# Attention, two MLP stages and a gathered adapter with layer norm

A Trainium2 kernel in Tile, and a series of changes to it. Each change is traced through the code, then its result is given.

The kernel processes B = 4 batches with T = V = 512, so NT = NV = 4; HID gives NH = 16 and HB = 4, and the 3·HB tiles of `m1` and `m2` fill the twelve `w` slots exactly. Per batch it loads `x` rows, transposes them on TensorE, projects queries, keys and values, takes a row softmax and applies the output projection, with the next batch's `qkv` written ahead of the current batch's `attend`. Two MLP loops follow, each accumulating four `acc` banks over 16 hidden blocks while the next block's `hidden` is computed ahead; the second adds `x` through identity matmuls, clamps, and interleaves the previous batch's adapter as a generator. Matmuls write eight PSUM banks, split between tags `acc` and `mm`, and VectorE and ScalarE evacuate them. All tiles come from tagged slot pools, and the dependencies between a tile's writes, reads and release order the engines and DMA queues.

## The inputs

The reference program's inputs, by name, type and shape:

~~~text
x: float32 [4, 512, 512]
itok_B_17_1546: int32 [4]
itok_B_1_2: int32 [4]
_lenS: int32 [4]
L0_cond_Wq: float32 [512, 512]
L0_cond_Wk: float32 [512, 512]
L0_cond_Wv: float32 [512, 512]
L0_cond_Wp: float32 [512, 512]
L0_cond_bp: float32 [512]
L0_cond_cW1: float32 [512, 2048]
L0_cond_cb1: float32 [2048]
L0_cond_cW2: float32 [2048, 512]
L0_cond_cb2: float32 [512]
L0_cond_mW1: float32 [1024, 2048]
L0_cond_mb1: float32 [2048]
L0_cond_mW2: float32 [2048, 512]
L0_cond_mb2: float32 [512]
L1_cond_W_down: float32 [3, 512, 256]
L1_cond_b_down: float32 [3, 256]
L1_cond_W_up: float32 [3, 256, 512]
L1_cond_b_up: float32 [3, 512]
L1_cond_ln_w: float32 [3, 512]
L1_cond_ln_b: float32 [3, 512]
~~~

## The kernel

This version passes the check below.

~~~python
from contextlib import ExitStack
import concourse.bass as bass
import concourse.tile as tile
from concourse import mybir
from concourse.masks import make_identity
from concourse._compat import with_exitstack
F32 = mybir.dt.float32
I32 = mybir.dt.int32
AF = mybir.ActivationFunctionType
ALU = mybir.AluOpType
AX = mybir.AxisListType
PSUM = bass.MemoryType.PSUM
@with_exitstack
def kernel_body(
    ctx: ExitStack,
    tc: tile.TileContext,
    x: bass.AP,
    codes: bass.AP,
    stream: bass.AP,
    Wq: bass.AP,
    Wk: bass.AP,
    Wv: bass.AP,
    Wp: bass.AP,
    bp: bass.AP,
    cW1: bass.AP,
    cb1: bass.AP,
    cW2: bass.AP,
    cb2: bass.AP,
    mW1: bass.AP,
    mb1: bass.AP,
    mW2: bass.AP,
    mb2: bass.AP,
    W_down: bass.AP,
    b_down: bass.AP,
    W_up: bass.AP,
    b_up: bass.AP,
    ln_w: bass.AP,
    ln_b: bass.AP,
    out: bass.AP,
):
    nc = tc.nc
    B, T, V = x.shape
    HID = cW1.shape[1]
    E, _, BN = W_down.shape
    P = 128
    NT = T // P
    NV = V // P
    NH = HID // P
    HB = NH // 4
    NB = BN // P
    SCALE = float(V) ** -0.5
    EPS = 1e-5
    const = ctx.enter_context(tc.tile_pool(name="const", bufs=1))
    wpool = ctx.enter_context(tc.tile_pool(name="weights", bufs=12))
    apool = ctx.enter_context(tc.tile_pool(name="acts", bufs=10))
    xpool = ctx.enter_context(tc.tile_pool(name="xin", bufs=4))
    rpool = ctx.enter_context(tc.tile_pool(name="rows", bufs=6))
    hpool = ctx.enter_context(tc.tile_pool(name="hid", bufs=3))
    small = ctx.enter_context(tc.tile_pool(name="small", bufs=4))
    ps_acc = ctx.enter_context(tc.tile_pool(name="ps_acc", bufs=4, space=PSUM))
    ps_mm = ctx.enter_context(tc.tile_pool(name="ps_mm", bufs=4, space=PSUM))
    def act(name):
        return apool.tile([P, 4, 512], F32, tag="act", name=name)
    def acc_bank(name):
        return ps_acc.tile([P, 512], F32, tag="acc", name=name)
    def mm_bank(name):
        return ps_mm.tile([P, 512], F32, tag="mm", name=name)
    def weight(eng, src, name):
        w = wpool.tile([P, 4, 512], F32, tag="w", name=name)
        eng.dma_start(out=w, in_=src.rearrange("(c p) n -> p c n", p=P))
        return w
    def load_x(b, what):
        rows = []
        for t in range(NT):
            xn = xpool.tile([P, V], F32, tag="x", name=f"x{what}_{b}_{t}")
            nc.sync.dma_start(out=xn, in_=x[b, t * P : (t + 1) * P, :])
            rows.append(xn)
        return rows
    evacs = [0]
    def evacuate(dst, src):
        evacs[0] += 1
        if evacs[0] % 2:
            nc.vector.tensor_copy(dst, src)
        else:
            nc.scalar.copy(dst, src)
    ident = const.tile([P, P], F32, name="ident")
    make_identity(nc, ident)
    x_rows = load_x(0, "a")
    wq = weight(nc.scalar, Wq, "wq")
    wk = weight(nc.scalar, Wk, "wk")
    wv = weight(nc.scalar, Wv, "wv")
    wp = weight(nc.scalar, Wp, "wp")
    bias_src = (bp, cb1, cb2, mb1, mb2)
    counts = [v.shape[0] // P for v in bias_src]
    nbias = sum(counts)
    bias_rows = const.tile([nbias, P], F32, name="bias_rows")
    at = 0
    for v, n in zip(bias_src, counts):
        nc.scalar.dma_start(
            out=bias_rows[at : at + n, :], in_=v.rearrange("(c p) -> c p", p=P)
        )
        at += n
    bias_ps = mm_bank("bias_ps")
    nc.tensor.transpose(bias_ps[:, :nbias], bias_rows, ident[:nbias, :nbias])
    bias = const.tile([P, nbias], F32, name="bias")
    nc.vector.tensor_copy(bias, bias_ps[:, :nbias])
    starts = [sum(counts[:i]) for i in range(len(counts))]
    bp_c, cb1_c, cb2_c, mb1_c, mb2_c = (
        bias[:, s : s + n] for s, n in zip(starts, counts)
    )
    pos_i = const.tile([P, NV], I32, name="pos_i")
    nc.gpsimd.iota(pos_i, pattern=[[P, NV]], base=0, channel_multiplier=1)
    pos = const.tile([P, NV], F32, name="pos")
    nc.vector.tensor_copy(pos, pos_i)
    code_i = const.tile([P, B], I32, name="code_i")
    nc.scalar.dma_start(out=code_i, in_=codes.partition_broadcast(P))
    code = const.tile([P, B], F32, name="code")
    nc.vector.tensor_copy(code, code_i)
    target = const.tile([P, B, NV], F32, name="target")
    for b in range(B):
        nc.vector.tensor_scalar(target[:, b, :], pos, code[:, b : b + 1], None, ALU.is_equal)
        nc.vector.tensor_add(target[:, b, :], target[:, b, :], cb2_c)
    str_i = const.tile([P, B], I32, name="str_i")
    nc.scalar.dma_start(out=str_i, in_=stream.partition_broadcast(P))
    ex = const.tile([P, B], F32, name="ex")
    nc.vector.tensor_copy(ex, str_i)
    wrap = const.tile([P, B], F32, name="wrap")
    nc.vector.tensor_scalar(wrap, ex, 0.0, float(E), ALU.is_lt, ALU.mult)
    nc.vector.tensor_add(ex, ex, wrap)
    nc.vector.tensor_scalar(ex, ex, 0.0, float(E - 1), ALU.max, ALU.min)
    ex_v = const.tile([P, B], F32, name="ex_v")
    nc.vector.tensor_scalar(ex_v, ex, float(V), None, ALU.mult)
    ex_bn = const.tile([P, B], F32, name="ex_bn")
    nc.vector.tensor_scalar(ex_bn, ex, float(BN), None, ALU.mult)
    idx_e = const.tile([P, B], I32, name="idx_e")
    nc.vector.tensor_copy(idx_e, ex)
    idx_d = const.tile([P, B, NV], I32, name="idx_d")
    idx_u = const.tile([P, B, NB], I32, name="idx_u")
    for b in range(B):
        nc.vector.tensor_scalar(idx_d[:, b, :], pos, ex_v[:, b : b + 1], None, ALU.add)
        nc.vector.tensor_scalar(idx_u[:, b, :], pos[:, :NB], ex_bn[:, b : b + 1], None, ALU.add)
    eps = const.tile([P, 1], F32, name="eps")
    nc.vector.memset(eps, EPS)
    c1, c2 = [], []
    for j in range(HB):
        cols = slice(j * 512, (j + 1) * 512)
        c1.append([weight(nc.gpsimd, cW1[:, cols], f"c1_{j}")])
        c2.append(weight(nc.gpsimd, cW2[cols, :], f"c2_{j}"))
    def project(w, src, dst):
        for d in range(NV):
            ps = acc_bank("proj")
            for c in range(NV):
                nc.tensor.matmul(
                    ps,
                    lhsT=w[:, c, d * P : (d + 1) * P],
                    rhs=src[:, c, :],
                    start=(c == 0),
                    stop=(c == NV - 1),
                )
            evacuate(dst[:, d, :], ps)
    def qkv(b, rows):
        xT = act(f"xT_{b}")
        for d in range(NV):
            ps = mm_bank("xT_ps")
            for t in range(NT):
                nc.tensor.transpose(
                    ps[:, t * P : (t + 1) * P], rows[t][:, d * P : (d + 1) * P], ident
                )
            evacuate(xT[:, d, :], ps)
        q = act(f"q_{b}")
        project(wq, xT, q)
        k = act(f"k_{b}")
        project(wk, xT, k)
        v = act(f"v_{b}")
        for t in range(NT):
            ps = acc_bank("v_ps")
            for c in range(NV):
                nc.tensor.matmul(
                    ps,
                    lhsT=xT[:, c, t * P : (t + 1) * P],
                    rhs=wv[:, c, :],
                    start=(c == 0),
                    stop=(c == NV - 1),
                )
            evacuate(v[:, t, :], ps)
        return q, k, v
    def softmax(b, q, k):
        rows = []
        for t in range(NT):
            ps = mm_bank("scores")
            for c in range(NV):
                nc.tensor.matmul(
                    ps,
                    lhsT=q[:, c, t * P : (t + 1) * P],
                    rhs=k[:, c, :],
                    start=(c == 0),
                    stop=(c == NV - 1),
                )
            top = small.tile([P, 1], F32, name="top")
            nc.vector.tensor_reduce(top, ps, AX.X, ALU.max)
            low = small.tile([P, 1], F32, name="low")
            nc.vector.tensor_scalar(low, top, -SCALE, None, ALU.mult)
            p = rpool.tile([P, T], F32, tag="row", name=f"p_{b}_{t}")
            total = small.tile([P, 1], F32, name="total")
            nc.scalar.activation(p, ps, AF.Exp, bias=low, scale=SCALE, accum_out=total)
            inv = small.tile([P, 1], F32, name="inv")
            nc.vector.reciprocal(inv, total)
            nc.vector.tensor_scalar(p, p, inv, None, ALU.mult)
            rows.append(p)
        return rows
    def attend(b, rows, v):
        pT = act(f"pT_{b}")
        for s in range(NT):
            ps = mm_bank("pT_ps")
            for t in range(NT):
                nc.tensor.transpose(
                    ps[:, t * P : (t + 1) * P], rows[t][:, s * P : (s + 1) * P], ident
                )
            evacuate(pT[:, s, :], ps)
        pre = act(f"pre_{b}")
        project(v, pT, pre)
        attn = act(f"attn_{b}")
        for d in range(NV):
            ps = acc_bank("attn_ps")
            for c in range(NV):
                nc.tensor.matmul(
                    ps,
                    lhsT=wp[:, c, d * P : (d + 1) * P],
                    rhs=pre[:, c, :],
                    start=(c == 0),
                    stop=(c == NV - 1),
                )
            nc.vector.tensor_scalar(attn[:, d, :], ps, bp_c[:, d : d + 1], None, ALU.add)
        return attn
    attn = []
    q, k, v = qkv(0, x_rows)
    for b in range(B):
        if b + 1 < B:
            x_rows = load_x(b + 1, "a")
        p_rows = softmax(b, q, k)
        v_b = v
        if b + 1 < B:
            q, k, v = qkv(b + 1, x_rows)
        attn.append(attend(b, p_rows, v_b))
    def hidden(w1, cb, srcs, b, h, name):
        ps = mm_bank(f"{name}_ps")
        j, r = divmod(h, 4)
        steps = [(w, s, c) for w, s in zip(w1[j], srcs) for c in range(NV)]
        for i, (w, s, c) in enumerate(steps):
            nc.tensor.matmul(
                ps,
                lhsT=w[:, c, r * P : (r + 1) * P],
                rhs=s[:, c, :],
                start=(i == 0),
                stop=(i == len(steps) - 1),
            )
        hT = hpool.tile([P, T], F32, tag="h", name=f"{name}_{b}_{h}")
        nc.scalar.activation(hT, ps, AF.Gelu, bias=cb[:, h : h + 1])
        return hT
    def gather_out(accs, w2, h, hT, stop):
        j, r = divmod(h, 4)
        for d in range(NV):
            nc.tensor.matmul(
                accs[d],
                lhsT=w2[j][:, r, d * P : (d + 1) * P],
                rhs=hT,
                start=(h == 0),
                stop=stop and h == NH - 1,
            )
    cms = []
    steps = [(b, h) for b in range(B) for h in range(NH)]
    ahead = hidden(c1, cb1_c, (attn[0],), 0, 0, "c")
    for i, (b, h) in enumerate(steps):
        hT = ahead
        if i + 1 < len(steps):
            nb, nh = steps[i + 1]
            ahead = hidden(c1, cb1_c, (attn[nb],), nb, nh, "c")
        if h == 0:
            accs = [acc_bank(f"cacc_{d}") for d in range(NV)]
        gather_out(accs, c2, h, hT, True)
        if h == NH - 1:
            cms_b = act(f"cms_{b}")
            for d in range(NV):
                nc.vector.tensor_scalar(
                    cms_b[:, d, :], accs[d], target[:, b, d : d + 1], None, ALU.add
                )
            cms.append(cms_b)
    m1, m2 = [], []
    for j in range(HB):
        cols = slice(j * 512, (j + 1) * 512)
        m1.append(
            [
                weight(nc.gpsimd, mW1[:V, cols], f"m1a_{j}"),
                weight(nc.gpsimd, mW1[V:, cols], f"m1b_{j}"),
            ]
        )
        m2.append(weight(nc.gpsimd, mW2[cols, :], f"m2_{j}"))
    wd_rows = W_down.rearrange("e h k -> (e h) k")
    wu_rows = W_up.rearrange("e k h -> (e k) h")
    bd_rows = b_down.rearrange("e (k o) -> (e k) o", o=1)
    def gathered(dst, rows, idx):
        nc.gpsimd.indirect_dma_start(
            out=dst,
            out_offset=None,
            in_=rows,
            in_offset=bass.IndirectOffsetOnAxis(ap=idx, axis=0),
        )
    def load_adapter(b):
        w = act(f"adw_{b}").rearrange("p c n -> p (c n)")
        wd = w[:, : NV * BN].rearrange("p (c n) -> p c n", c=NV)
        wu = w[:, NV * BN : NV * BN + NB * V].rearrange("p (c n) -> p c n", c=NB)
        bd = small.tile([P, NB], F32, name="bd")
        for c in range(NV):
            gathered(wd[:, c, :], wd_rows, idx_d[:, b, c : c + 1])
        for c in range(NB):
            gathered(wu[:, c, :], wu_rows, idx_u[:, b, c : c + 1])
            gathered(bd[:, c : c + 1], bd_rows, idx_u[:, b, c : c + 1])
        aff = act(f"aff_{b}")
        for i, rows in enumerate((b_up, ln_w, ln_b)):
            gathered(aff[:, i, :], rows, idx_e[:, b : b + 1])
        return wd, wu, bd, aff
    def down(b, y, wd, bd):
        g = act(f"g_{b}")
        for n in range(NB):
            ps = mm_bank("down_ps")
            for c in range(NV):
                nc.tensor.matmul(
                    ps,
                    lhsT=wd[:, c, n * P : (n + 1) * P],
                    rhs=y[:, c, :],
                    start=(c == 0),
                    stop=(c == NV - 1),
                )
            nc.scalar.activation(g[:, n, :], ps, AF.Gelu, bias=bd[:, n : n + 1])
        return g
    def up(b, t, y, g, wu, aff, mv):
        tok = slice(t * P, (t + 1) * P)
        ps = mm_bank("up_ps")
        for n in range(NB):
            nc.tensor.matmul(ps, lhsT=g[:, n, tok], rhs=wu[:, n, :], start=(n == 0), stop=False)
        for c in range(NV):
            nc.tensor.matmul(
                ps[:, c * P : (c + 1) * P],
                lhsT=y[:, c, tok],
                rhs=ident,
                start=False,
                stop=(c == NV - 1),
            )
        h = rpool.tile([P, V], F32, tag="row", name=f"res_{b}_{t}")
        nc.vector.tensor_add(h, ps, aff[:, 0, :])
        stats = small.tile([P, 6], F32, name="stats")
        nc.vector.bn_stats(stats, h)
        nc.vector.bn_aggr(mv[:, t, :], stats)
        return h
    def normalise(b, rows, aff, mv):
        rstd = small.tile([P, NT], F32, name="rstd")
        nc.scalar.activation(rstd, mv[:, :, 1], AF.Sqrt, bias=eps)
        nc.vector.reciprocal(rstd, rstd)
        for t in range(NT):
            h = rows[t]
            nc.vector.tensor_scalar(
                h, h, mv[:, t, 0:1], rstd[:, t : t + 1], ALU.subtract, ALU.mult
            )
            nc.vector.tensor_mul(h, h, aff[:, 1, :])
            nc.vector.tensor_add(h, h, aff[:, 2, :])
            nc.sync.dma_start(out=out[b, t * P : (t + 1) * P, :], in_=h)
    def adapter(b, y, wd, wu, bd, aff):
        g = down(b, y, wd, bd)
        yield
        mv = small.tile([P, NT, 2], F32, name="mv")
        rows = []
        for t in range(NT):
            rows.append(up(b, t, y, g, wu, aff, mv))
            yield
        normalise(b, rows, aff, mv)
    pending = iter(())
    ahead = hidden(m1, mb1_c, (attn[0], cms[0]), 0, 0, "m")
    for i, (b, h) in enumerate(steps):
        hT = ahead
        if i + 1 < len(steps):
            nb, nh = steps[i + 1]
            ahead = hidden(m1, mb1_c, (attn[nb], cms[nb]), nb, nh, "m")
        next(pending, None)
        if h == 0:
            accs = [acc_bank(f"macc_{d}") for d in range(NV)]
            x_rows = load_x(b, "m")
        gather_out(accs, m2, h, hT, False)
        if h == 8:
            ad = load_adapter(b)
        if h == NH - 1:
            y = cms[b]
            for d in range(NV):
                for t in range(NT):
                    nc.tensor.matmul(
                        accs[d][:, t * P : (t + 1) * P],
                        lhsT=x_rows[t][:, d * P : (d + 1) * P],
                        rhs=ident,
                        start=False,
                        stop=(t == NT - 1),
                    )
                nc.vector.scalar_tensor_tensor(
                    y[:, d, :], accs[d], mb2_c[:, d : d + 1], y[:, d, :], ALU.add, ALU.add
                )
                nc.vector.tensor_scalar(y[:, d, :], y[:, d, :], 0.0, 1.0, ALU.max, ALU.min)
            pending = adapter(b, y, *ad)
    for _ in pending:
        pass
_INS = [
    "x",
    "itok_B_17_1546",
    "itok_B_1_2",
    "L0_cond_Wq",
    "L0_cond_Wk",
    "L0_cond_Wv",
    "L0_cond_Wp",
    "L0_cond_bp",
    "L0_cond_cW1",
    "L0_cond_cb1",
    "L0_cond_cW2",
    "L0_cond_cb2",
    "L0_cond_mW1",
    "L0_cond_mb1",
    "L0_cond_mW2",
    "L0_cond_mb2",
    "L1_cond_W_down",
    "L1_cond_b_down",
    "L1_cond_W_up",
    "L1_cond_b_up",
    "L1_cond_ln_w",
    "L1_cond_ln_b",
]
def kernel(**inputs):
    import numpy as np
    import concourse.bacc as bacc
    from concourse.bass_utils import run_bass_kernel_spmd
    nc = bacc.Bacc("TRN2", target_bir_lowering=False, num_devices=1)
    arrays, args = {}, []
    for name in _INS:
        a = np.ascontiguousarray(inputs[name])
        arrays[f"in_{name}"] = a
        args.append(
            nc.dram_tensor(
                f"in_{name}", a.shape, mybir.dt.from_np(a.dtype), kind="ExternalInput"
            ).ap()
        )
    out = nc.dram_tensor("out_0", tuple(inputs["x"].shape), F32, kind="ExternalOutput").ap()
    with tile.TileContext(nc) as tc:
        kernel_body(tc, *args, out)
    r = run_bass_kernel_spmd(nc, [arrays], core_ids=[0])
    return r.results[0]["out_0"]
~~~

## The check

Each version is built for the chip and then run in the instruction-level simulator with its race detector on. The run must end, and the outputs must be finite and agree with the reference within bounds. A version can fail by a data race (a PSUM bank conflict among them), a semaphore race, a deadlock, NaN or inf, wrong values, a read of memory that it has not written, or a refusal by the build. The simulator fills memory that was never written with NaN and refuses most reads of bytes that still belong to an earlier tile. Tile gives a tile its slot at its first write; tiles of one tag take their slots in the order in which the code first writes them, while other ready work may be reordered; a deadlock over slots is found when the kernel is built.

## Change 1, to the kernel above

~~~diff
--- before.py
+++ after.py
@@ -53,8 +53,8 @@
     const = ctx.enter_context(tc.tile_pool(name="const", bufs=1))
     wpool = ctx.enter_context(tc.tile_pool(name="weights", bufs=12))
     apool = ctx.enter_context(tc.tile_pool(name="acts", bufs=10))
-    xpool = ctx.enter_context(tc.tile_pool(name="xin", bufs=4))
-    rpool = ctx.enter_context(tc.tile_pool(name="rows", bufs=6))
+    xpool = ctx.enter_context(tc.tile_pool(name="xin", bufs=6))
+    rpool = ctx.enter_context(tc.tile_pool(name="rows", bufs=5))
     hpool = ctx.enter_context(tc.tile_pool(name="hid", bufs=3))
     small = ctx.enter_context(tc.tile_pool(name="small", bufs=4))
     ps_acc = ctx.enter_context(tc.tile_pool(name="ps_acc", bufs=4, space=PSUM))
@@ -85,18 +85,44 @@
             nc.scalar.copy(dst, src)
     ident = const.tile([P, P], F32, name="ident")
     make_identity(nc, ident)
+    wq = weight(nc.sync, Wq, "wq")
+    wk = weight(nc.scalar, Wk, "wk")
     x_rows = load_x(0, "a")
-    wq = weight(nc.scalar, Wq, "wq")
-    wk = weight(nc.scalar, Wk, "wk")
     wv = weight(nc.scalar, Wv, "wv")
-    wp = weight(nc.scalar, Wp, "wp")
+    wp = weight(nc.sync, Wp, "wp")
+    def transposed(w, name):
+        wT = act(name)
+        for d in range(NV):
+            ps = mm_bank("wT_ps")
+            for c in range(NV):
+                nc.tensor.transpose(
+                    ps[:, c * P : (c + 1) * P], w[:, c, d * P : (d + 1) * P], ident
+                )
+            evacuate(wT[:, d, :], ps)
+        return wT
+    def product(aT, b, name):
+        out = wpool.tile([P, 4, 512], F32, tag="w", name=name)
+        for i in range(NV):
+            ps = acc_bank("prod_ps")
+            for c in range(NV):
+                nc.tensor.matmul(
+                    ps,
+                    lhsT=aT[:, c, i * P : (i + 1) * P],
+                    rhs=b[:, c, :],
+                    start=(c == 0),
+                    stop=(c == NV - 1),
+                )
+            evacuate(out[:, i, :], ps)
+        return out
+    w_qk = product(transposed(wq, "wqT"), transposed(wk, "wkT"), "w_qk")
+    w_vp = product(transposed(wv, "wvT"), wp, "w_vp")
     bias_src = (bp, cb1, cb2, mb1, mb2)
     counts = [v.shape[0] // P for v in bias_src]
     nbias = sum(counts)
     bias_rows = const.tile([nbias, P], F32, name="bias_rows")
     at = 0
     for v, n in zip(bias_src, counts):
-        nc.scalar.dma_start(
+        nc.gpsimd.dma_start(
             out=bias_rows[at : at + n, :], in_=v.rearrange("(c p) -> c p", p=P)
         )
         at += n
@@ -113,7 +139,7 @@
     pos = const.tile([P, NV], F32, name="pos")
     nc.vector.tensor_copy(pos, pos_i)
     code_i = const.tile([P, B], I32, name="code_i")
-    nc.scalar.dma_start(out=code_i, in_=codes.partition_broadcast(P))
+    nc.gpsimd.dma_start(out=code_i, in_=codes.partition_broadcast(P))
     code = const.tile([P, B], F32, name="code")
     nc.vector.tensor_copy(code, code_i)
     target = const.tile([P, B, NV], F32, name="target")
@@ -121,7 +147,7 @@
         nc.vector.tensor_scalar(target[:, b, :], pos, code[:, b : b + 1], None, ALU.is_equal)
         nc.vector.tensor_add(target[:, b, :], target[:, b, :], cb2_c)
     str_i = const.tile([P, B], I32, name="str_i")
-    nc.scalar.dma_start(out=str_i, in_=stream.partition_broadcast(P))
+    nc.gpsimd.dma_start(out=str_i, in_=stream.partition_broadcast(P))
     ex = const.tile([P, B], F32, name="ex")
     nc.vector.tensor_copy(ex, str_i)
     wrap = const.tile([P, B], F32, name="wrap")
@@ -158,7 +184,7 @@
                     stop=(c == NV - 1),
                 )
             evacuate(dst[:, d, :], ps)
-    def qkv(b, rows):
+    def transposed_x(b, rows):
         xT = act(f"xT_{b}")
         for d in range(NV):
             ps = mm_bank("xT_ps")
@@ -167,23 +193,11 @@
                     ps[:, t * P : (t + 1) * P], rows[t][:, d * P : (d + 1) * P], ident
                 )
             evacuate(xT[:, d, :], ps)
-        q = act(f"q_{b}")
-        project(wq, xT, q)
-        k = act(f"k_{b}")
-        project(wk, xT, k)
-        v = act(f"v_{b}")
-        for t in range(NT):
-            ps = acc_bank("v_ps")
-            for c in range(NV):
-                nc.tensor.matmul(
-                    ps,
-                    lhsT=xT[:, c, t * P : (t + 1) * P],
-                    rhs=wv[:, c, :],
-                    start=(c == 0),
-                    stop=(c == NV - 1),
-                )
-            evacuate(v[:, t, :], ps)
-        return q, k, v
+        return xT
+    def queries(b, xT):
+        u = act(f"u_{b}")
+        project(w_qk, xT, u)
+        return u
     def softmax(b, q, k):
         rows = []
         for t in range(NT):
@@ -208,7 +222,7 @@
             nc.vector.tensor_scalar(p, p, inv, None, ALU.mult)
             rows.append(p)
         return rows
-    def attend(b, rows, v):
+    def attend(b, rows, x_rows):
         pT = act(f"pT_{b}")
         for s in range(NT):
             ps = mm_bank("pT_ps")
@@ -217,31 +231,43 @@
                     ps[:, t * P : (t + 1) * P], rows[t][:, s * P : (s + 1) * P], ident
                 )
             evacuate(pT[:, s, :], ps)
-        pre = act(f"pre_{b}")
-        project(v, pT, pre)
+        mix = act(f"mix_{b}")
+        for d in range(NV):
+            ps = acc_bank("mix_ps")
+            for s in range(NT):
+                nc.tensor.matmul(
+                    ps,
+                    lhsT=x_rows[s][:, d * P : (d + 1) * P],
+                    rhs=pT[:, s, :],
+                    start=(s == 0),
+                    stop=(s == NT - 1),
+                )
+            evacuate(mix[:, d, :], ps)
         attn = act(f"attn_{b}")
         for d in range(NV):
             ps = acc_bank("attn_ps")
             for c in range(NV):
                 nc.tensor.matmul(
                     ps,
-                    lhsT=wp[:, c, d * P : (d + 1) * P],
-                    rhs=pre[:, c, :],
+                    lhsT=w_vp[:, c, d * P : (d + 1) * P],
+                    rhs=mix[:, c, :],
                     start=(c == 0),
                     stop=(c == NV - 1),
                 )
             nc.vector.tensor_scalar(attn[:, d, :], ps, bp_c[:, d : d + 1], None, ALU.add)
         return attn
     attn = []
-    q, k, v = qkv(0, x_rows)
+    xT = transposed_x(0, x_rows)
+    u = queries(0, xT)
     for b in range(B):
+        rows_b = x_rows
         if b + 1 < B:
             x_rows = load_x(b + 1, "a")
-        p_rows = softmax(b, q, k)
-        v_b = v
+        p_rows = softmax(b, u, xT)
         if b + 1 < B:
-            q, k, v = qkv(b + 1, x_rows)
-        attn.append(attend(b, p_rows, v_b))
+            xT = transposed_x(b + 1, x_rows)
+            u = queries(b + 1, xT)
+        attn.append(attend(b, p_rows, rows_b))
     def hidden(w1, cb, srcs, b, h, name):
         ps = mm_bank(f"{name}_ps")
         j, r = divmod(h, 4)
~~~

The change folds `Wq` with `Wk` and `Wv` with `Wp` into new tiles `w_qk` and `w_vp`, attends over `x_rows` directly, and resizes `xin` to 6 and `rows` to 5. Two things are to be checked: whether `w_qk` and `w_vp` multiply out to the original scores and projection, and whether six `xin` slots suffice for `load_x(b + 1, "a")` while `attend` still needs batch `b`'s rows.

`product` accumulates `aT[:, c, i * P : (i + 1) * P]` as `lhsT` against `b[:, c, :]`, which is aT.T @ b. From `wqT` and `wkT` this is Wq·Wkᵀ, so the scores are x·Wq·Wkᵀ·xᵀ; from `wvT` and `wp` it is Wv·Wp, applied to p·x. Both are the original products regrouped.

`load_x(0, "a")` takes four of the six `x` slots, and the last readers of those rows are the `mix_ps` matmuls of `attend(0, ...)`, through `rows_b`. `load_x(1, "a")` puts rows 0 and 1 in the two free slots, and row 2 waits. `transposed_x(1, x_rows)` stands before that `attend`. Each of its four `xT_ps` tiles opens with the t = 0 transpose, which row 0 permits, and none can pass t = 2. They hold all four `mm` slots.

`pT_ps` of `attend(0, ...)` waits for an `mm` slot. Without it there is no `pT`, no `mix_ps` matmul and no release of a batch 0 row, so row 2 never loads. The circle is closed and the build deadlocks.

Verdict: it deadlocks.

Result: the version deadlocked.

~~~text
DeadlockException: Deadlock detected!
Tile xa_1_2_351 (needed by I-352, InstDMACopy from kernel.py::76) is waiting for a slot of tag 'x' of pool 'xin' (bufs=6); all of that tag's slots are held by xa_0_0_91, xa_0_1_93, xa_0_2_95, xa_0_3_97, xa_1_0_347, xa_1_1_349.
Tile m2_0_1805 (needed by I-1806, InstDMACopy from kernel.py::70) is waiting for a slot of tag 'w' of pool 'weights' (bufs=12); all of that tag's slots are held by c1_0_281, c1_1_285, c1_2_289, c1_3_293, c2_0_283, c2_1_287, c2_2_291, c2_3_295, m1a_0_1801, m1b_0_1803, w_qk_153, w_vp_203.
Tile pT_ps_466 (needed by I-467, InstMatmult from kernel.py::230) is waiting for a slot of tag 'mm' of pool 'ps_mm' (bufs=4); all of that tag's slots are held by xT_ps_416, xT_ps_422, xT_ps_428, xT_ps_434.
[cut]
~~~

## Change 2, to the kernel above

~~~diff
--- before.py
+++ after.py
@@ -53,9 +53,9 @@
     const = ctx.enter_context(tc.tile_pool(name="const", bufs=1))
     wpool = ctx.enter_context(tc.tile_pool(name="weights", bufs=12))
     apool = ctx.enter_context(tc.tile_pool(name="acts", bufs=10))
-    xpool = ctx.enter_context(tc.tile_pool(name="xin", bufs=4))
-    rpool = ctx.enter_context(tc.tile_pool(name="rows", bufs=6))
-    hpool = ctx.enter_context(tc.tile_pool(name="hid", bufs=3))
+    xpool = ctx.enter_context(tc.tile_pool(name="xin", bufs=8))
+    rpool = ctx.enter_context(tc.tile_pool(name="rows", bufs=4))
+    hpool = ctx.enter_context(tc.tile_pool(name="hid", bufs=2))
     small = ctx.enter_context(tc.tile_pool(name="small", bufs=4))
     ps_acc = ctx.enter_context(tc.tile_pool(name="ps_acc", bufs=4, space=PSUM))
     ps_mm = ctx.enter_context(tc.tile_pool(name="ps_mm", bufs=4, space=PSUM))
@@ -85,11 +85,36 @@
             nc.scalar.copy(dst, src)
     ident = const.tile([P, P], F32, name="ident")
     make_identity(nc, ident)
+    wq = weight(nc.sync, Wq, "wq")
+    wk = weight(nc.scalar, Wk, "wk")
     x_rows = load_x(0, "a")
-    wq = weight(nc.scalar, Wq, "wq")
-    wk = weight(nc.scalar, Wk, "wk")
     wv = weight(nc.scalar, Wv, "wv")
-    wp = weight(nc.scalar, Wp, "wp")
+    wp = weight(nc.sync, Wp, "wp")
+    def transposed(w, name):
+        wT = act(name)
+        for d in range(NV):
+            ps = mm_bank("wT_ps")
+            for c in range(NV):
+                nc.tensor.transpose(
+                    ps[:, c * P : (c + 1) * P], w[:, c, d * P : (d + 1) * P], ident
+                )
+            evacuate(wT[:, d, :], ps)
+        return wT
+    def product(aT, b, out):
+        for i in range(NV):
+            ps = acc_bank("prod_ps")
+            for c in range(NV):
+                nc.tensor.matmul(
+                    ps,
+                    lhsT=aT[:, c, i * P : (i + 1) * P],
+                    rhs=b[:, c, :],
+                    start=(c == 0),
+                    stop=(c == NV - 1),
+                )
+            evacuate(out[:, i, :], ps)
+        return out
+    w_qk = product(transposed(wq, "wqT"), transposed(wk, "wkT"), wq)
+    w_vp = product(transposed(wv, "wvT"), wp, wv)
     bias_src = (bp, cb1, cb2, mb1, mb2)
     counts = [v.shape[0] // P for v in bias_src]
     nbias = sum(counts)
@@ -113,7 +138,7 @@
     pos = const.tile([P, NV], F32, name="pos")
     nc.vector.tensor_copy(pos, pos_i)
     code_i = const.tile([P, B], I32, name="code_i")
-    nc.scalar.dma_start(out=code_i, in_=codes.partition_broadcast(P))
+    nc.gpsimd.dma_start(out=code_i, in_=codes.partition_broadcast(P))
     code = const.tile([P, B], F32, name="code")
     nc.vector.tensor_copy(code, code_i)
     target = const.tile([P, B, NV], F32, name="target")
@@ -121,7 +146,7 @@
         nc.vector.tensor_scalar(target[:, b, :], pos, code[:, b : b + 1], None, ALU.is_equal)
         nc.vector.tensor_add(target[:, b, :], target[:, b, :], cb2_c)
     str_i = const.tile([P, B], I32, name="str_i")
-    nc.scalar.dma_start(out=str_i, in_=stream.partition_broadcast(P))
+    nc.gpsimd.dma_start(out=str_i, in_=stream.partition_broadcast(P))
     ex = const.tile([P, B], F32, name="ex")
     nc.vector.tensor_copy(ex, str_i)
     wrap = const.tile([P, B], F32, name="wrap")
@@ -158,7 +183,7 @@
                     stop=(c == NV - 1),
                 )
             evacuate(dst[:, d, :], ps)
-    def qkv(b, rows):
+    def transposed_x(b, rows):
         xT = act(f"xT_{b}")
         for d in range(NV):
             ps = mm_bank("xT_ps")
@@ -167,23 +192,11 @@
                     ps[:, t * P : (t + 1) * P], rows[t][:, d * P : (d + 1) * P], ident
                 )
             evacuate(xT[:, d, :], ps)
-        q = act(f"q_{b}")
-        project(wq, xT, q)
-        k = act(f"k_{b}")
-        project(wk, xT, k)
-        v = act(f"v_{b}")
-        for t in range(NT):
-            ps = acc_bank("v_ps")
-            for c in range(NV):
-                nc.tensor.matmul(
-                    ps,
-                    lhsT=xT[:, c, t * P : (t + 1) * P],
-                    rhs=wv[:, c, :],
-                    start=(c == 0),
-                    stop=(c == NV - 1),
-                )
-            evacuate(v[:, t, :], ps)
-        return q, k, v
+        return xT
+    def queries(b, xT):
+        u = act(f"u_{b}")
+        project(w_qk, xT, u)
+        return u
     def softmax(b, q, k):
         rows = []
         for t in range(NT):
@@ -208,7 +221,7 @@
             nc.vector.tensor_scalar(p, p, inv, None, ALU.mult)
             rows.append(p)
         return rows
-    def attend(b, rows, v):
+    def attend(b, rows, x_rows):
         pT = act(f"pT_{b}")
         for s in range(NT):
             ps = mm_bank("pT_ps")
@@ -217,31 +230,43 @@
                     ps[:, t * P : (t + 1) * P], rows[t][:, s * P : (s + 1) * P], ident
                 )
             evacuate(pT[:, s, :], ps)
-        pre = act(f"pre_{b}")
-        project(v, pT, pre)
+        mix = act(f"mix_{b}")
+        for d in range(NV):
+            ps = acc_bank("mix_ps")
+            for s in range(NT):
+                nc.tensor.matmul(
+                    ps,
+                    lhsT=x_rows[s][:, d * P : (d + 1) * P],
+                    rhs=pT[:, s, :],
+                    start=(s == 0),
+                    stop=(s == NT - 1),
+                )
+            evacuate(mix[:, d, :], ps)
         attn = act(f"attn_{b}")
         for d in range(NV):
             ps = acc_bank("attn_ps")
             for c in range(NV):
                 nc.tensor.matmul(
                     ps,
-                    lhsT=wp[:, c, d * P : (d + 1) * P],
-                    rhs=pre[:, c, :],
+                    lhsT=w_vp[:, c, d * P : (d + 1) * P],
+                    rhs=mix[:, c, :],
                     start=(c == 0),
                     stop=(c == NV - 1),
                 )
             nc.vector.tensor_scalar(attn[:, d, :], ps, bp_c[:, d : d + 1], None, ALU.add)
         return attn
     attn = []
-    q, k, v = qkv(0, x_rows)
+    xT = transposed_x(0, x_rows)
+    u = queries(0, xT)
     for b in range(B):
+        rows_b = x_rows
         if b + 1 < B:
             x_rows = load_x(b + 1, "a")
-        p_rows = softmax(b, q, k)
-        v_b = v
+        p_rows = softmax(b, u, xT)
         if b + 1 < B:
-            q, k, v = qkv(b + 1, x_rows)
-        attn.append(attend(b, p_rows, v_b))
+            xT = transposed_x(b + 1, x_rows)
+            u = queries(b + 1, xT)
+        attn.append(attend(b, p_rows, rows_b))
     def hidden(w1, cb, srcs, b, h, name):
         ps = mm_bank(f"{name}_ps")
         j, r = divmod(h, 4)
~~~

The change folds the four attention weights into two products written over `wq` and `wv`, attends over `x_rows`, and resizes `xin`, `rows` and `hid` to 8, 4 and 2. Two things are to be checked: whether each in-place `product` writes only after every read of the old weight, and whether the three resized pools hold all tiles that must be live together.

Both `transposed` calls are evaluated before `product` runs, and its body reads only `wqT` and `wkT` while `evacuate` writes `wq[:, i, :]`. Already at i = 0 the matmuls read `aT[:, c, ...]` for all four c, hence every slice of `wqT`, which stems from all sixteen transposes of `wq`. The old `wq` is therefore fully read before its first overwrite. For `wv`, i = 0 reads every slice of `wvT`, so its sixteen transposes are done too. Scores then use `w_qk` against `xT`, and the output uses `w_vp`.

In `xin`, `rows_b` keeps four rows until the `mix_ps` matmuls while four rows of b + 1 load: eight. In `rows`, `attend(b, ...)` reads the four `p` tiles before the next `softmax`, and `normalise` runs on the sixth `next` of 16: four. In `hid`, `hT` and `ahead` make two. These fourteen 2 KiB tiles take 28 KiB; with 96, 80, 1 and under 2 for `const`, the sum stays below the ≈208 KiB of the Trainium skill's "SBUF — State Buffer" page.

Verdict: it passes the check.

Result: the version passed the check.

## Change 3, on top of change 2

~~~diff
--- before.py
+++ after.py
@@ -100,7 +100,8 @@
                 )
             evacuate(wT[:, d, :], ps)
         return wT
-    def product(aT, b, out):
+    def product(aT, b, name):
+        out = wpool.tile([P, 4, 512], F32, tag="w", name=name)
         for i in range(NV):
             ps = acc_bank("prod_ps")
             for c in range(NV):
@@ -113,15 +114,15 @@
                 )
             evacuate(out[:, i, :], ps)
         return out
-    w_qk = product(transposed(wq, "wqT"), transposed(wk, "wkT"), wq)
-    w_vp = product(transposed(wv, "wvT"), wp, wv)
+    w_qk = product(transposed(wq, "wqT"), transposed(wk, "wkT"), "w_qk")
+    w_vp = product(transposed(wv, "wvT"), wp, "w_vp")
     bias_src = (bp, cb1, cb2, mb1, mb2)
     counts = [v.shape[0] // P for v in bias_src]
     nbias = sum(counts)
     bias_rows = const.tile([nbias, P], F32, name="bias_rows")
     at = 0
     for v, n in zip(bias_src, counts):
-        nc.scalar.dma_start(
+        nc.gpsimd.dma_start(
             out=bias_rows[at : at + n, :], in_=v.rearrange("(c p) -> c p", p=P)
         )
         at += n
~~~

The change gives each `product` result its own `wpool` tile instead of overwriting `wq` and `wv`, and moves the bias loads to the gpsimd queue. Two things are to be checked: whether the twelve `w` slots serve the two extra tiles and the `c1`/`c2` loads without a circular wait, and whether `bias_rows` is fully loaded before its transpose reads it.

Under tag `w` the first writes are `wq`, `wk`, `wv`, `wp`, `w_qk`, `w_vp`, then eight `c1`/`c2` tiles in pairs: fourteen tiles for twelve slots. The pairs for j = 0, 1 and 2 fill slots seven to twelve, and the j = 3 pair waits for two releases. `wq`, `wk` and `wv` are last read by their `transposed` calls and `wp` by the second `product`. Those need loads, `ident`, PSUM banks and evacuations, and nothing from `c1` or `c2`. Four slots come free where two are needed, and ten tiles stay live.

Five gpsimd DMAs write `bias_rows[at : at + n, :]`, with `at` advancing through `counts` to `nbias`, so each row is written once into a `const` tile that owns its slot. The transpose reads all `nbias` rows and depends on all five writes. The Trainium skill's page "DMA: Bandwidth & Descriptors" says that the full 16 increments mean all data landed, on the software path as on the hardware one. The transpose therefore waits for five full completions and reads complete rows.

Verdict: it passes the check.

Result: the version passed the check.

## Change 4, on top of change 3

~~~diff
--- before.py
+++ after.py
@@ -53,9 +53,9 @@
     const = ctx.enter_context(tc.tile_pool(name="const", bufs=1))
     wpool = ctx.enter_context(tc.tile_pool(name="weights", bufs=12))
     apool = ctx.enter_context(tc.tile_pool(name="acts", bufs=10))
-    xpool = ctx.enter_context(tc.tile_pool(name="xin", bufs=8))
-    rpool = ctx.enter_context(tc.tile_pool(name="rows", bufs=4))
-    hpool = ctx.enter_context(tc.tile_pool(name="hid", bufs=2))
+    xpool = ctx.enter_context(tc.tile_pool(name="xin", bufs=4))
+    rpool = ctx.enter_context(tc.tile_pool(name="rows", bufs=6))
+    hpool = ctx.enter_context(tc.tile_pool(name="hid", bufs=3))
     small = ctx.enter_context(tc.tile_pool(name="small", bufs=4))
     ps_acc = ctx.enter_context(tc.tile_pool(name="ps_acc", bufs=4, space=PSUM))
     ps_mm = ctx.enter_context(tc.tile_pool(name="ps_mm", bufs=4, space=PSUM))
~~~

The change sets the `xin`, `rows` and `hid` pools to 4, 6 and 3 slots, leaving the folded attention as it is. Two things are to be checked: whether batch `b + 1`'s rows can get `xin` slots before `transposed_x` needs them, given that `attend` reads batch `b`'s rows later, and whether the resized pools together fit in SBUF.

`load_x(0, "a")` fills all four `x` slots. `rows_b` hands these rows to `attend(0, ...)`, whose `mix_ps` matmuls read them last, so row 0 of `load_x(1, "a")` waits for those matmuls. They read `pT[:, s, :]`, which is evacuated from `pT_ps`. `transposed_x(1, x_rows)` stands before `attend(0, ...)`, and both draw on tag `mm`, whose tiles are first written in code order: four `scores`, four `xT_ps` of batch 1, then `pT_ps`.

The first write of that `xT_ps` transposes `rows[0]` of batch 1, which is not loaded, so `pT_ps` may not be written even though `mm` slots are free. Row 0 waits for `mix_ps`, `mix_ps` for `pT`, `pT_ps` for its turn behind `xT_ps`, and `xT_ps` for row 0. Four slots serve a span in which eight rows must be live, and the build deadlocks.

For space, 4 + 6 + 3 tiles of 2 KiB take 26 KiB; with 96, 80, 1 and under 2 for `const` the sum is below 205 KiB, which fits.

Verdict: it deadlocks.

Result: the version deadlocked.

~~~text
DeadlockException: Deadlock detected!
Tile xa_1_0_347 (needed by I-348, InstDMACopy from kernel.py::76) is waiting for a slot of tag 'x' of pool 'xin' (bufs=4); all of that tag's slots are held by xa_0_0_91, xa_0_1_93, xa_0_2_95, xa_0_3_97.
Tile m2_0_1805 (needed by I-1806, InstDMACopy from kernel.py::70) is waiting for a slot of tag 'w' of pool 'weights' (bufs=12); all of that tag's slots are held by c1_0_281, c1_1_285, c1_2_289, c1_3_293, c2_0_283, c2_1_287, c2_2_291, c2_3_295, m1a_0_1801, m1b_0_1803, w_qk_153, w_vp_203.
If the tiles on a line above must be live at the same time, raise bufs= for their tag or give some of them another tag.
  line 473, in kernel: with tile.TileContext(nc) as tc:
~~~

## Change 5, to the kernel above

~~~diff
--- before.py
+++ after.py
@@ -53,8 +53,8 @@
     const = ctx.enter_context(tc.tile_pool(name="const", bufs=1))
     wpool = ctx.enter_context(tc.tile_pool(name="weights", bufs=12))
     apool = ctx.enter_context(tc.tile_pool(name="acts", bufs=10))
-    xpool = ctx.enter_context(tc.tile_pool(name="xin", bufs=4))
-    rpool = ctx.enter_context(tc.tile_pool(name="rows", bufs=6))
+    xpool = ctx.enter_context(tc.tile_pool(name="xin", bufs=6))
+    rpool = ctx.enter_context(tc.tile_pool(name="rows", bufs=5))
     hpool = ctx.enter_context(tc.tile_pool(name="hid", bufs=3))
     small = ctx.enter_context(tc.tile_pool(name="small", bufs=4))
     ps_acc = ctx.enter_context(tc.tile_pool(name="ps_acc", bufs=4, space=PSUM))
~~~

The change raises `xin` from 4 to 6 slots and lowers `rows` from 6 to 5, touching nothing else. Two things are to be checked: whether five `row` slots cover the four rows that `softmax` or `adapter` holds at once, with later rows waiting only on reads that can finish, and whether the enlarged total still fits in a partition of SBUF.

`softmax` writes four `p` tiles of tag `row`, and `attend(b, ...)` transposes them before the next `softmax` stands in the code. With five slots, `p_1_0` takes the fifth and `p_1_1` waits for `p_0_0`, whose last reader is a `pT_ps` transpose of `attend(0, ...)`, which needs nothing from batch 1's softmax. An adapter holds four `res` rows. It yields five times, so `normalise` runs on the sixth `next`, within the 16 steps before `pending` is replaced. The next adapter's second row waits only for an `out` DMA already written in the code. With six `x` slots, `xa_1_2` waits for `xa_0_0`, last read by the transposes of `qkv(0, x_rows)`.

Per partition, `weights` takes 12 × 8 = 96 KiB, `acts` 80, `xin` 12, `rows` 10 and `hid` 6. `small` has eight tags of four 32-byte slots, 1 KiB. `const` stays under 2: `ident` and `bias_rows` are 512 bytes each, `bias` is 176, and the rest are 64 or less. The sum is below 207 KiB, and the Trainium skill's page "SBUF — State Buffer" gives ≈208 usable.

Verdict: it passes the check.

Result: the version passed the check.
